# A change to a kernel

A Trainium2 kernel in raw Bass. Each change is traced through the code before it is run; then its result is given, and at the end why.

## The inputs

From the reference program:

~~~python
kernel_name = 'mk_conv_preact_d1_conv_nchw256_f5c960'
_drawn_inputs = setup_inputs
def setup_inputs(seed: int = 0):
    np.random.seed(seed)
    _w = jnp.asarray
    def _rec_inputs():
        import jax
        import jax.numpy as jnp
        _gk = jax.random.key(seed)
        x = -0.0003482 + 1 * jax.random.normal(jax.random.fold_in(_gk, 1), (8, 256, 96, 96), jnp.float32)
        return x
    x = _rec_inputs()
    def _L0_conv_setup():
        import jax, jax.numpy as jnp
        import numpy as np
        NUM_HEADS = 8
        DIM_HEAD_QK = 32
        DIM_HEAD_V = 32
        BLOCK = 8
        HALO = 3
        WIN = BLOCK + 2 * HALO
        SCALE = DIM_HEAD_QK ** (-0.5)
        def rel_logits_1d(q, rel_k, permute_mask):
            N, H, W, d = q.shape
            rel_size = rel_k.shape[0]
            win = (rel_size + 1) // 2
            x = jnp.einsum('nhwd,rd->nhwr', q, rel_k)
            x = x.reshape(N * H, W, rel_size)
            x = jnp.pad(x, ((0, 0), (0, 0), (0, 1))).reshape(N * H, -1)
            x = jnp.pad(x, ((0, 0), (0, rel_size - W)))
            x = x.reshape(N * H, W + 1, rel_size)[:, :W, win - 1:]
            x = jnp.broadcast_to(x.reshape(N, H, 1, W, win), (N, H, win, W, win))
            return jnp.transpose(x, permute_mask)
        def pos_embed_rel(q, height_rel, width_rel):
            BH, NB, HW, d = q.shape
            qb = q.reshape(-1, BLOCK, BLOCK, d)
            rel_w = rel_logits_1d(qb, width_rel, (0, 1, 3, 2, 4))
            rel_h = rel_logits_1d(jnp.swapaxes(qb, 1, 2), height_rel, (0, 3, 1, 4, 2))
            return (rel_h + rel_w).reshape(BH, NB, HW, WIN * WIN)
        key = jax.random.key(seed)
        k1, k2, k3, k4, k5 = jax.random.split(key, 5)
        dim = 256
        std = dim ** (-0.5)
        x = jax.random.normal(k1, (8, 256, 96, 96), dtype=jnp.float32)
        q_weight = jax.random.normal(k2, (256, 256), dtype=jnp.float32) * std
        kv_weight = jax.random.normal(k3, (512, 256), dtype=jnp.float32) * std
        height_rel = jax.random.normal(k4, (2 * WIN - 1, DIM_HEAD_QK), dtype=jnp.float32) * SCALE
        width_rel = jax.random.normal(k5, (2 * WIN - 1, DIM_HEAD_QK), dtype=jnp.float32) * SCALE
        return {'x': x, 'q_weight': q_weight, 'kv_weight': kv_weight, 'height_rel': height_rel, 'width_rel': width_rel}
    _L0_conv_all = _L0_conv_setup()
    _L0_conv_in = {k: v for k, v in _L0_conv_all.items() if k in ('q_weight', 'kv_weight', 'height_rel', 'width_rel', )}
    del _L0_conv_all
    return {
        "x": x,
        "L0_conv_q_weight": _L0_conv_in["q_weight"],
        "L0_conv_kv_weight": _L0_conv_in["kv_weight"],
        "L0_conv_height_rel": _L0_conv_in["height_rel"],
        "L0_conv_width_rel": _L0_conv_in["width_rel"],
    }
def setup_inputs(seed=0):
    import zlib
    import numpy as np
    out = dict(_drawn_inputs(seed))
    spreads = {}
    factors = {}
    for name, (base, spread) in spreads.items():
        noise = np.random.default_rng([zlib.crc32(name.encode()), seed]).standard_normal(out[name].shape)
        drawn = base * np.exp(spread * noise) if base else spread * noise
        out[name] = jnp.asarray(drawn.astype(out[name].dtype))
    for name, factor in factors.items():
        out[name] = (out[name] * factor).astype(out[name].dtype)
    return out
~~~

## The kernel

This version passes the check below. Parts that the changes do not touch are left out, as marked.

~~~python
import numpy as np
import concourse.bass as bass
from concourse import mybir
from contextlib import ExitStack
F32 = mybir.dt.float32
F16 = mybir.dt.float16
ACT = mybir.ActivationFunctionType
ALU = mybir.AluOpType
AX = mybir.AxisListType
P = 128
IMGS, CH, SIDE = 8, 256, 96
HEADS, DH = 8, 32
BLOCK, HALO = 8, 3
WIN = BLOCK + 2 * HALO
KEYS = WIN * WIN
NQ = BLOCK * BLOCK
NB = SIDE // BLOCK
STRIPS = IMGS * NB
HALVES = CH // P
GROUPS = 2
PAIRS = 2
STEPS = GROUPS * NB
ROWS = 16
COLS = 104
VTILES = COLS // BLOCK
CHUNK = 6 * NQ
# ... lines 27 to 36 stand in the diff
    with ctx:
        def sb(name, shape, dt):
            return ctx.enter_context(nc.sbuf_tensor(name, shape, dt))
        def pb(name):
            return ctx.enter_context(nc.psum_tensor(name, [P, 512], F32))
        def sem(name):
            return ctx.enter_context(nc.semaphore(name))
        xraw = sb("xraw", [P, 2, HALVES, WIN * SIDE], F32)
        xs = sb("xs", [P, 2, 2, HALVES, COLS, ROWS], F16)
        xn = sb("xn", [P, WIN * SIDE], F32)
# ... lines 47 to 53 stand in the diff
        pt = sb("pt", [P, 2, 2, 2, PAIRS, P], F16)
        negmax = sb("negmax", [P, 2, PAIRS], F32)
        sums = sb("sums", [P, 2, BATCH, PAIRS], F32)
        rinv = sb("rinv", [P, BATCH, PAIRS], F32)
        osb = sb("osb", [P, NB, GROUPS * PAIRS, DH], F32)
        ostage = sb("ostage", [P, HALVES, BLOCK, SIDE], F32)
        w_hl = sb("w_hl", [P, 3, 2, HALVES, CH], F16)
        r_hl = sb("r_hl", [P, 2, CLASSES, P], F16)
        onehot = sb("onehot", [P, KEYS], F16)
        ident = sb("ident", [P, P], F32)
        mean8 = sb("mean8", [P, P], F32)
        table = sb("table", [P, STRIPS + 2, TAB], F32)
        cur = sb("cur", [P, TAB], F32)
        bst = sb("bst", [P, HALVES, 2 * NB, 6], F32)
# ... lines 68 to 81 stand in the diff
        zeros_set = sem("zeros_set")
        stat_in = [sem("stat_in0"), sem("stat_in1")]
        stat_used = sem("stat_used")
        w_scaled = sem("w_scaled")
        w_hi = sem("w_hi")
        w_lo = sem("w_lo")
        dve_step = sem("dve_step")
        pool_step = sem("pool_step")
        passed = sem("passed")
        moments = sem("moments")
        averaged = sem("averaged")
        rooted = sem("rooted")
# ... lines 94 to 105 stand in the diff
        pt_done = sem("pt_done")
        pt_hi = sem("pt_hi")
        pt_lo = sem("pt_lo")
        pv_done = sem("pv_done")
        o_out = sem("o_out")
# ... lines 111 to 117 stand in the diff
            for i, w in enumerate((wq, wk, wv)):
                sp.dma_start(wraw[:, i, :], w.rearrange("p h c -> p (h c)")).then_inc(const_in, 16)
            sp.dma_start(onehot[:], onehot_c).then_inc(const_in, 16)
            sp.dma_start(ident[:], ident_c).then_inc(const_in, 16)
            sp.dma_start(mean8[:], mean8_c).then_inc(const_in, 16)
            sp.wait_ge(rel_zero, 1)
            for h in range(4):
                dst = rraw[DH * h:DH * h + DH]
                sp.dma_start(dst[:, 0:BLOCK, DH * h + WIN:DH * h + 2 * WIN], relw).then_inc(const_in, 16)
                sp.dma_start(dst[:, BLOCK:CLASSES, DH * h:DH * h + WIN], relh).then_inc(const_in, 16)
            def load_rows(dst_par, b, n, row0, rows, done):
                sp.dma_start(xraw[:, dst_par, :, 0:rows * SIDE],
                             x[b, :, :, bass.ds(BLOCK * n + row0, rows), :]
                             .rearrange("p h r w -> p h (r w)")).then_inc(done, 16)
# ... lines 132 to 158 stand in the diff
        @block.gpsimd
        def _(pool):
            nc.gpsimd.memset(qdiag[:].rearrange("p g s m r q -> p (g s m r q)"), 0.0).then_inc(zeros_set, 1)
            nc.gpsimd.memset(bdiag[:].rearrange("p g s m r q -> p (g s m r q)"), 0.0).then_inc(zeros_set, 1)
# ... lines 163 to 168 stand in the diff
                pool.wait_ge(x_in[par], loads)
                pool.sem_inc(passed, 1)
                pool.sem_clear(pool_step)
                nc.gpsimd.tensor_copy(cur[:].unsqueeze(1), table[:, bass.ds(t, 1), :]).then_inc(pool_step, 1)
                pool.wait_ge(pool_step, 1)
                done = 1
                for h in range(HALVES):
                    for kind, (r0, r1) in enumerate(((0, HALO), (HALO, HALO + BLOCK), (HALO + BLOCK, WIN))):
                        e = 4 * kind + 2 * h
                        nc.gpsimd.tensor_scalar(xn[:, r0 * SIDE:r1 * SIDE], xraw[:, par, h, r0 * SIDE:r1 * SIDE],
                                                cur[:, e:e + 1], cur[:, e + 1:e + 2], ALU.mult, ALU.add)\
                            .then_inc(pool_step, 1)
                        done += 1
                    pool.wait_ge(pool_step, done)
                    src = xn[:].rearrange("p (r c) -> p r c", c=SIDE)
                    hi = xs[:, par, 0, h, HALO:HALO + SIDE, 0:WIN].rearrange("p c r -> p r c")
                    lo = xs[:, par, 1, h, HALO:HALO + SIDE, 0:WIN].rearrange("p c r -> p r c")
                    nc.gpsimd.tensor_copy(hi, src).then_inc(pool_step, 1)
                    done += 1
                    pool.wait_ge(pool_step, done)
                    nc.gpsimd.tensor_tensor(lo, src, hi, ALU.subtract).then_inc(pool_step, 1)
                    done += 1
                    pool.wait_ge(pool_step, done)
                pool.sem_inc(xs_ready, 1)
            for k in range(2):
                normalise(k, k, 16)
            with pool.Fori(0, IMGS) as b:
# ... lines 196 to 206 stand in the diff
            return xs[:, par, hl, h, c0:c0 + 48, HALO:HALO + BLOCK]
        def kview(par, hl, h, c):
            c0 = HALO + KCOLS * c
            return xs[:, par, hl, h, c0:c0 + KCOLS, 0:WIN]
# ... lines 211 to 224 stand in the diff
                        for ws, ms in PASSES:
                            src = qnat[:, c, ms, :]
                            dst = tps[:, 0:CHUNK]
                            if cls < BLOCK:
                                v, o = (a.rearrange("p (m j i) -> p m j i", i=BLOCK, j=BLOCK)[:, :, cls, :]
                                        for a in (src, dst))
                            else:
                                v, o = (a.rearrange("p (a i) -> p a i", i=BLOCK)[:, :, cls - BLOCK]
                                        for a in (src, dst))
                            mm = nc.tensor.matmul(o, r_hl[:, ws, cls, :], v, start=first,
                                                  stop=(cls == CLASSES - 1 and ws == 1), skip_group_check=True)
                            first = False
                else:
                    w = 0 if kind == "q" else 1
                    n = 0
                    for h in range(HALVES):
                        for ws, ms in PASSES:
                            if kind == "q":
                                v, cols = qview(par, ms, h, c), CHUNK
                            else:
                                v, cols = kview(par, ms, h, c), KCOLS * WIN
# ... lines 246 to 254 stand in the diff
                        tile = xs[:, par, ws, h, BLOCK * m:BLOCK * m + BLOCK, :].rearrange("p c r -> p (c r)")
# ... lines 256 to 268 stand in the diff
                        nc.tensor.matmul(o, qdiag[:, g, ws, m, r, :],
                                         kimg[:, g, ms, BLOCK * m:BLOCK * m + WIN, :],
                                         start=(n == 0), stop=False)
                    for ws in range(2):
                        mm = nc.tensor.matmul(o, bdiag[:, g, ws, m, r, :], onehot[:],
                                              start=False, stop=(ws == 1))
                mm.then_inc(s_done, 1)
            def turn(s, q):
# ... lines 277 to 296 stand in the diff
                    n = 0
# ... lines 298 to 304 stand in the diff
            def finish(bt, batches, fins):
                pe.wait_ge(o_out, batches)
                pe.wait_ge(res_done, fins)
                for j in range(BATCH):
                    m = BATCH * bt + j
# ... lines 310 to 380 stand in the diff
                if not isinstance(q, int):
                    act.wait_ge(pt_done, q - 1)
                if batches is not None:
                    act.wait_ge(o_out, batches)
                for r in range(PAIRS):
                    e = nc.scalar.activation(prob[:, buf, r, 0:WIN, 0:WIN],
                                             scores[buf][:, KEYS * r:KEYS * r + KEYS]
                                             .rearrange("p (c r) -> p c r", r=WIN), ACT.Exp, bias=negmax[:, buf, r:r + 1],
                                             accum_out=sums[:, (s // BATCH) % 2, m % BATCH, r:r + 1])
                e.then_inc(exp_done, 1)
            def high(s, q):
# ... lines 392 to 429 stand in the diff
            def settle(ins):
# ... lines 431 to 437 stand in the diff
            dve.wait_ge(w_scaled, 1)
            dve.wait_ge(w_hi, 1)
            nc.vector.tensor_tensor(w_hl[:, :, 1, :, :].rearrange("p w h c -> p w (h c)"), wraw,
# ... lines 441 to 447 stand in the diff
                    dve.wait_ge(stat_in[n % 2], b * (8 * NB) + 16 * (n // 2 + 1))
                    for h in range(HALVES):
                        for c in range(2):
# ... lines 451 to 457 stand in the diff
                st.then_inc(dve_step, 1)
                dve.wait_ge(dve_step, b * 2 + 1)
                nc.vector.tensor_copy(mvall[:, bass.ds(b, 1), :, :], mv[:].unsqueeze(1)).then_inc(dve_step, 1)
                dve.wait_ge(dve_step, b * 2 + 2)
            own[0] = 2 * IMGS
            means = mvall[:].rearrange("p b h s -> p (b h) s")[:, :, 0]
            varis = mvall[:].rearrange("p b h s -> p (b h) s")[:, :, 1]
            nc.vector.tensor_copy(stat[:, 0, :], means).then_inc(moments, 1)
            dve.wait_ge(averaged, 1)
            settle(nc.vector.tensor_copy(stat[:, 2, :], fps[:, 0:16]))
            settle(nc.vector.tensor_tensor(stat[:, 3, :], means, stat[:, 2, :], ALU.subtract))
            settle(nc.vector.tensor_tensor(stat[:, 3, :], stat[:, 3, :], stat[:, 3, :], ALU.mult))
            nc.vector.tensor_tensor(stat[:, 1, :], varis, stat[:, 3, :], ALU.add).then_inc(moments, 1)
            dve.wait_ge(averaged, 2)
            nc.vector.tensor_scalar(stat[:, 4, :], fps[:, 16:32], EPS, None, ALU.add).then_inc(moments, 1)
            dve.wait_ge(rooted, 1)
            settle(nc.vector.reciprocal(stat[:, 3, :], stat[:, 5, :]))
            settle(nc.vector.tensor_tensor(stat[:, 5, :], stat[:, 3, :], stat[:, 3, :], ALU.mult))
            settle(nc.vector.tensor_tensor(stat[:, 5, :], stat[:, 5, :], stat[:, 4, :], ALU.mult))
            settle(nc.vector.tensor_scalar(stat[:, 5, :], stat[:, 5, :], -0.5, 1.5, ALU.mult, ALU.add))
            settle(nc.vector.tensor_tensor(stat[:, 3, :], stat[:, 3, :], stat[:, 5, :], ALU.mult))
            settle(nc.vector.scalar_tensor_tensor(out=stat[:, 1, :], in0=stat[:, 2, :], scalar=-1.0,
                                                  in1=stat[:, 3, :], op0=ALU.mult, op1=ALU.mult))
            settle(nc.vector.memset(table[:].rearrange("p t e -> p (t e)"), 0.0))
            for b in range(IMGS):
                for e in range(2):
                    src = stat[:, 3 if e == 0 else 1, 2 * b:2 * b + 2]
                    for kind in range(3):
                        dst = table[:, NB * b:NB * b + NB, 4 * kind + e:4 * kind + e + 3:2]
                        first, last = (1 if kind == 0 else 0), (NB - 1 if kind == 2 else NB)
                        settle(nc.vector.tensor_copy(dst[:, first:last, :],
                                                     src.unsqueeze(1).to_broadcast([P, last - first, 2])))
            nc.vector.memset(negmax[:].rearrange("p a b -> p (a b)"), 0.0).then_inc(table_set, 1)
            dve.wait_ge(zeros_set, 5)
# ... lines 492 to 519 stand in the diff
                nc.vector.tensor_reduce(negmax[:, buf, :],
                                        scores[buf][:, 0:PAIRS * KEYS].rearrange("p (r k) -> p r k", r=PAIRS),
                                        axis=AX.X, op=ALU.max, negate=True).then_inc(max_done, 1)
            def low(s, q):
                buf = s % 2
                dve.wait_ge(pt_hi, q + 1)
                lo_of(pt[:, buf, 1, :, :, :].rearrange("p t r c -> p (t r c)"), ptps[buf][:, :],
# ... lines 527 to 533 stand in the diff
                    p0 = NQ * half_
                    src = ops[p0:p0 + NQ, :].rearrange("p (m r c) -> p m r c", m=BATCH, r=PAIRS)[
                        :, :, :, DH * half_:DH * half_ + DH]
                    ins = nc.vector.tensor_tensor(
                        osb[p0:p0 + NQ, BATCH * bt:BATCH * bt + BATCH, PAIRS * g:PAIRS * g + PAIRS, :], src,
                        rinv[p0:p0 + NQ, :, :].unsqueeze(3).to_broadcast([NQ, BATCH, PAIRS, DH]), ALU.mult)
                ins.then_inc(o_out, 1)
                return steps + 1
# ... lines 542 to 548 stand in the diff
                    xr = xraw[:, par, h, HALO * SIDE:(HALO + BLOCK) * SIDE]\
                        .rearrange("p (i c) -> p i c", c=SIDE)[:, :, c0:c0 + BATCH * BLOCK]\
                        .rearrange("p i (m j) -> p i m j", j=BLOCK)
                    dst = ostage[:, h, :, c0:c0 + BATCH * BLOCK].rearrange("p i (m j) -> p i m j", j=BLOCK)
                    ins = nc.vector.tensor_tensor(dst, src, xr, ALU.add)
# ... lines 554 to 596 stand in the diff
    x = np.asarray(x)
    q_w, kv_w = np.asarray(L0_conv_q_weight), np.asarray(L0_conv_kv_weight)
    h_rel, w_rel = np.asarray(L0_conv_height_rel), np.asarray(L0_conv_width_rel)
    xp = np.zeros((IMGS, P, HALVES, SIDE + 2 * HALO, SIDE), np.float32)
    xp[:, :, :, HALO:HALO + SIDE] = x.reshape(IMGS, 4, 2, DH, SIDE, SIDE).transpose(0, 1, 3, 2, 4, 5)\
        .reshape(IMGS, P, HALVES, SIDE, SIDE)
    def lay(w):
        return np.ascontiguousarray(w.reshape(CH, 4, 2, DH).transpose(1, 3, 2, 0).reshape(P, HALVES, CH))
    kv = kv_w.reshape(HEADS, 2, DH, CH)
    windows = np.arange(WIN)[None, :] + (WIN - 1) - np.arange(BLOCK)[:, None]
    arrays = {
        "x": xp,
        "wq": lay(q_w),
        "wk": lay(kv[:, 0].reshape(CH, CH)),
        "wv": lay(kv[:, 1].reshape(CH, CH)),
        "relw": np.ascontiguousarray(w_rel[windows].transpose(2, 0, 1)),
        "relh": np.ascontiguousarray(h_rel[windows].transpose(2, 0, 1)),
    }
    oh = np.zeros((4, DH, WIN, WIN), np.float16)
# ... lines 616 to 624 left out
    out = nc.dram_tensor("out_x", (IMGS, P, HALVES, SIDE, SIDE), F32, kind="ExternalOutput").ap()
# ... lines 626 to 628 left out
    return np.ascontiguousarray(got.reshape(IMGS, 4, DH, 2, SIDE, SIDE).transpose(0, 1, 3, 2, 4, 5)
                                .reshape(IMGS, CH, SIDE, SIDE))
~~~

## The check

Each version is built for the chip and then run in the instruction-level simulator with its race detector on. The run must end, and the outputs must be finite and agree with the reference within bounds. A version can fail by a data race, a semaphore race, a deadlock, NaN or inf, wrong values, a read of memory that it has not written, or a refusal by the build. The simulator fills memory that was never written with NaN and refuses most reads of bytes that still belong to an earlier tile. The race detector takes semaphore waits and drains, with what follows from them, as order. Queue order serves between TensorE's matmuls and transposes, except in the row-tile case below; on another engine it does not order a compute instruction's write after an earlier compute instruction's read, whatever the distance. It also counts as data races, when nothing orders them, two engines on one PSUM bank and 32-partition quadrant, reads included; two matmuls from different row tiles of one tiling mode into one bank and quadrant; and two Pool instructions in which different Q7 cores both read or both write the same 16 partitions, the cores being counted from each operand's start partition. A wait on an engine's compute instruction covers its earlier compute instructions. Most reads of SBUF or PSUM bytes last written under another tensor's name are refused, padding included.

## Change 1, to the kernel above

~~~diff
--- before.py
+++ after.py
@@ -27,10 +27,24 @@
 KCOLS = 32
 TASKS = [("q", 0), ("k", 0), ("q", 1), ("k", 1), ("b", 0), ("k", 2), ("b", 1)]
 NT = len(TASKS)
+def projections():
+    plan = [[] for _ in range(STEPS)]
+    for k in range(NT):
+        plan[k].append(("t", k))
+        plan[NB + k].append(("t", k))
+    free = [NT + k for k in range(NB - NT)] + [NB + k for k in range(5)] + [NB + NT, NB + NT + 1, NB + NT + 2]
+    for v, step in enumerate(free):
+        plan[step].append(("v", v))
+    return plan
 BATCH = 4
 CLASSES = 2 * BLOCK
 SCALE = float(DH) ** -0.5
 EPS = 1e-5
+PLAN = projections()
+PROJ = sum(map(len, PLAN))
+AHEAD = NT + VTILES
+VX_STEP = NT
+assert PROJ == 2 * NT + VTILES
 TAB = 12
 def build(nc, x, wq, wk, wv, relw, relh, onehot_c, ident_c, mean8_c, out):
     ctx = ExitStack()
@@ -47,7 +61,7 @@
         kimg = sb("kimg", [P, GROUPS, 2, COLS, WIN], F16)
         qdiag = sb("qdiag", [P, GROUPS, 2, NB, PAIRS, 2 * NQ], F16)
         bdiag = sb("bdiag", [P, GROUPS, 2, NB, PAIRS, 2 * NQ], F16)
-        vt = sb("vt", [P, 2, VTILES, CH], F16)
+        vt = sb("vt", [P, 2, 2, VTILES, CH], F16)
         qnat = sb("qnat", [P, 2, 2, CHUNK], F16)
         bnat = sb("bnat", [P, 2, 2, CHUNK], F16)
         prob = sb("prob", [P, 2, PAIRS, ROWS, ROWS], F32)
@@ -68,14 +82,14 @@
         mv = sb("mv", [P, HALVES, 2], F32)
         mvall = sb("mvall", [P, IMGS, HALVES, 2], F32)
         stat = sb("stat", [P, 6, IMGS * HALVES], F32)
-        rraw = sb("rraw", [P, CLASSES, P], F32)
-        wraw = vt[:, 0, :, :].rearrange("p m c -> p (m c)").bitcast(F32)[:, 0:3 * HALVES * CH]\
-            .rearrange("p (w c) -> p w c", w=3)
+        wraw, rraw = (vt[:, k].rearrange("p s m c -> p (s m c)").bitcast(F32)[:, 0:n]
+                      for k, n in enumerate((3 * HALVES * CH, CLASSES * P)))
+        wraw = wraw.rearrange("p (w c) -> p w c", w=3)
+        rraw = rraw.rearrange("p (k c) -> p k c", k=CLASSES)
         scores = [pb("scores0"), pb("scores1")]
         ptps = [pb("ptps0"), pb("ptps1")]
         ops = pb("ops")
-        tps = pb("tps")
-        vps = pb("vps")
+        proj = [pb("proj0"), pb("proj1")]
         fps = pb("fps")
         const_in = sem("const_in")
         rel_zero = sem("rel_zero")
@@ -94,12 +108,9 @@
         table_set = sem("table_set")
         x_in = [sem("x_in0"), sem("x_in1")]
         xs_ready = sem("xs_ready")
-        task_done = sem("task_done")
-        task_hi = sem("task_hi")
-        task_lo = sem("task_lo")
-        v_done = sem("v_done")
-        v_hi = sem("v_hi")
-        v_lo = sem("v_lo")
+        proj_done = sem("proj_done")
+        proj_hi = sem("proj_hi")
+        proj_lo = sem("proj_lo")
         s_done = sem("s_done")
         max_done = sem("max_done")
         exp_done = sem("exp_done")
@@ -111,7 +122,9 @@
         fin_done = sem("fin_done")
         res_done = sem("res_done")
         out_sem = sem("out_sem")
+        stage_free = sem("stage_free")
         N_CONST = 16 * (6 + 8)
+        HEAD = 1
         block = ctx.enter_context(nc.Block())
         @block.sync
         def _(sp):
@@ -132,27 +145,27 @@
             with sp.Fori(0, IMGS) as b:
                 for n in range(NB):
                     if n >= 2:
-                        sp.wait_ge(stat_used, b * NB + (n - 1))
+                        sp.wait_ge(stat_used, b * NB + (n - 1 + HEAD))
                     else:
-                        sp.wait_ge(stat_used, b * NB)
+                        sp.wait_ge(stat_used, b * NB + HEAD)
                     load_rows(n % 2, b, n, HALO, BLOCK, stat_in[n % 2])
-            sp.wait_ge(stat_used, STRIPS)
+            sp.wait_ge(stat_used, STRIPS + HEAD)
             for n in range(2):
                 load_rows(n, 0, n, 0, WIN, x_in[n])
             with sp.Fori(0, IMGS - 1) as b:
                 with sp.Fori(0, NB // 2 - 1) as n2:
                     for k in range(2):
-                        sp.wait_ge(res_done, b * (3 * NB) + n2 * 6 + 3 * (k + 1))
+                        sp.wait_ge(res_done, b * (3 * NB) + n2 * 6 + (3 * (k + 1) + HEAD))
                         load_rows(k, b, n2 * 2 + (k + 2), 0, WIN, x_in[k])
                 for k in range(2):
-                    sp.wait_ge(res_done, b * (3 * NB) + 3 * (NB - 2 + k + 1))
+                    sp.wait_ge(res_done, b * (3 * NB) + (3 * (NB - 2 + k + 1) + HEAD))
                     load_rows(k, b + 1, k, 0, WIN, x_in[k])
             with sp.Fori(0, NB // 2 - 1) as n2:
                 for k in range(2):
-                    sp.wait_ge(res_done, n2 * 6 + (3 * NB * (IMGS - 1) + 3 * (k + 1)))
+                    sp.wait_ge(res_done, n2 * 6 + (3 * NB * (IMGS - 1) + 3 * (k + 1) + HEAD))
                     load_rows(k, IMGS - 1, n2 * 2 + (k + 2), 0, WIN, x_in[k])
             for k in range(2):
-                sp.wait_ge(res_done, 3 * (STRIPS - 2 + k + 1))
+                sp.wait_ge(res_done, 3 * (STRIPS - 2 + k + 1) + HEAD)
                 load_rows(k, 0, k, 0, WIN, x_in[k])
             for k in range(2):
                 sp.wait_ge(x_in[k], 16 * (STRIPS // 2 + 1))
@@ -163,6 +176,7 @@
             nc.gpsimd.memset(xs[:].rearrange("p k s h c r -> p (k s h c r)"), 0.0).then_inc(zeros_set, 1)
             nc.gpsimd.memset(kimg[:].rearrange("p g s c r -> p (g s c r)"), 0.0).then_inc(zeros_set, 1)
             nc.gpsimd.memset(prob[:].rearrange("p a b c r -> p (a b c r)"), 0.0).then_inc(zeros_set, 1)
+            pool.sem_inc(stage_free, HEAD)
             pool.wait_ge(zeros_set, 5)
             pool.wait_ge(table_set, 1)
             def normalise(par, t, loads):
@@ -196,11 +210,13 @@
                 with pool.Fori(0, NB // 2) as n2:
                     for k in range(2):
                         t = pool.snap(b * NB + n2 * 2 + k)
-                        pool.wait_ge(res_done, t * 3 + 3)
+                        pool.wait_ge(res_done, t * 3 + (3 + HEAD))
                         pool.dma_start(out[b, :, :, bass.ds(n2 * (2 * BLOCK) + BLOCK * k, BLOCK), :],
                                        ostage[:]).then_inc(out_sem, 16)
-                        pool.wait_ge(task_done, t * (2 * NT) + 2 * NT)
+                        pool.wait_ge(proj_done, t * PROJ + (AHEAD + NT))
                         normalise(k, t + 2, b * (8 * NB) + n2 * 16 + 32)
+                        pool.wait_ge(out_sem, t * 16 + 16)
+                        pool.sem_inc(stage_free, 1)
             pool.wait_ge(out_sem, 16 * STRIPS)
         def qview(par, hl, h, c):
             c0 = HALO + 48 * c
@@ -211,14 +227,20 @@
         PASSES = ((0, 0), (0, 1), (1, 0))
         @block.tensor
         def _(pe):
+            pe.sem_inc(pv_done, HEAD)
             pe.wait_ge(const_in, N_CONST)
             pe.wait_ge(moments, 1)
             nc.tensor.matmul(fps[:, 0:16], mean8[:], stat[:, 0, :], start=True, stop=True).then_inc(averaged, 1)
             pe.wait_ge(moments, 2)
             nc.tensor.matmul(fps[:, 16:32], mean8[:], stat[:, 1, :], start=True, stop=True).then_inc(averaged, 1)
+            def bank_of(p):
+                number, bank = p
+                if not isinstance(number, int) or number >= 2:
+                    pe.wait_ge(proj_lo, number - 1)
+                return proj[bank]
             def task(k, g, par, idx):
                 kind, c = TASKS[k]
-                pe.wait_ge(task_lo, idx)
+                tps = bank_of(idx)
                 if kind == "b":
                     first = True
                     for cls in range(CLASSES):
@@ -246,9 +268,9 @@
                             mm = nc.tensor.matmul(tps[:, 0:cols], w_hl[:, w, ws, h, P * g:P * g + P], v,
                                                   start=(n == 0), stop=(n == 5))
                             n += 1
-                mm.then_inc(task_done, 1)
+                mm.then_inc(proj_done, 1)
             def values(m, par, idx):
-                pe.wait_ge(v_lo, idx)
+                vps = bank_of(idx)
                 n = 0
                 for h in range(HALVES):
                     for ws, ms in PASSES:
@@ -256,13 +278,13 @@
                         mm = nc.tensor.matmul(vps[:, 0:CH], tile, w_hl[:, 2, ms, h, :],
                                               start=(n == 0), stop=(n == 5))
                         n += 1
-                mm.then_inc(v_done, 1)
+                mm.then_inc(proj_done, 1)
             def score(s, q, half):
                 g, m, buf = s // NB, s % NB, s % 2
                 if q is not None:
                     pe.wait_ge(exp_done, q - 1)
                 if m == 0:
-                    pe.wait_ge(task_lo, half)
+                    pe.wait_ge(proj_lo, half)
                 for r in range(PAIRS):
                     o = scores[buf][:, KEYS * r:KEYS * r + KEYS]
                     for n, (ws, ms) in enumerate(PASSES):
@@ -277,20 +299,18 @@
                 buf = s % 2
                 pe.wait_ge(exp_done, q + 1)
                 if not isinstance(q, int) or q >= 2:
-                    pe.wait_ge(pt_lo, q - 1)
+                    pe.wait_ge(pt_lo, q - 1 + HEAD)
                 for tile in range(2):
                     for r in range(PAIRS):
                         c = (tile * PAIRS + r) * P
                         keys = prob[:, buf, r, BLOCK * tile:BLOCK * tile + BLOCK, :].rearrange("p c r -> p (c r)")
                         mm = nc.tensor.transpose(ptps[buf][:, c:c + P], keys, ident[:])
                 mm.then_inc(pt_done, 1)
-            def weigh(s, q, vcount):
+            def weigh(s, q, par, batches):
                 g, m, buf = s // NB, s % NB, s % 2
-                pe.wait_ge(pt_lo, q + 1)
-                if g == 0:
-                    pe.wait_ge(v_lo, vcount)
+                pe.wait_ge(pt_lo, q + (1 + HEAD))
                 if m % BATCH == 0:
-                    pe.wait_ge(o_out, q_batches(q, s))
+                    pe.wait_ge(o_out, batches)
                 for r in range(PAIRS):
                     o = ops[:, (m % BATCH * PAIRS + r) * 64:(m % BATCH * PAIRS + r) * 64 + 64]
                     c = 64 * (PAIRS * g + r)
@@ -298,7 +318,7 @@
                     for tile in range(2):
                         for ws, ms in PASSES:
                             mm = nc.tensor.matmul(o, pt[:, buf, ws, tile, r, :],
-                                                  vt[:, ms, m + tile, c:c + 64],
+                                                  vt[:, par, ms, m + tile, c:c + 64],
                                                   start=(n == 0), stop=(n == 5))
                             n += 1
                 mm.then_inc(pv_done, 1)
@@ -310,71 +330,70 @@
                     mm = nc.tensor.transpose(fps[:, P * j:P * j + P],
                                              osb[:, m, :, :].rearrange("p r d -> p (r d)"), ident[:])
                 mm.then_inc(fin_done, 1)
-            strip = {}
-            def q_batches(q, s):
-                return strip["batches"] + s // BATCH
             pe.wait_ge(zeros_set, 5)
             pe.wait_ge(w_lo, 2)
             pe.wait_ge(xs_ready, 1)
             for k in range(NT):
-                task(k, 0, 0, k)
+                task(k, 0, 0, (k, k % 2))
             for m in range(VTILES):
-                values(m, 0, m)
-            score(0, None, NT)
-            score(1, None, NT)
+                values(m, 0, (NT + m, (NT + m) % 2))
+            score(0, None, AHEAD)
+            score(1, None, AHEAD)
             turn(0, 0)
             with pe.Fori(0, STRIPS // 2) as t2:
                 q0 = pe.snap(t2 * (2 * STEPS))
-                k0 = pe.snap(t2 * (4 * NT) + NT)
-                v0 = pe.snap(t2 * (2 * VTILES) + VTILES)
+                p0 = pe.snap(t2 * (2 * PROJ) + AHEAD)
                 b0 = pe.snap(t2 * 12)
                 f0 = pe.snap(t2 * 6)
                 x0 = pe.snap(t2 * 2)
+                n = 0
                 for k in range(2):
-                    strip["batches"] = b0 + 6 * k
                     for s in range(STEPS):
                         q = q0 + (STEPS * k + s)
-                        s2 = (s + 2) % STEPS
-                        score(s2, q + 2, k0 + (2 * NT * k + (NT if s2 == NB else 2 * NT)))
                         turn((s + 1) % STEPS, q + 1)
-                        if s == NB:
+                        if s == 0:
+                            pe.wait_ge(proj_lo, p0 + n)
+                        weigh(s, q, k, b0 + (6 * k + s // BATCH + HEAD))
+                        written = PROJ * k + sum(map(len, PLAN[:max(s - 1, 0)]))
+                        score((s + 2) % STEPS, q + 2, p0 + written)
+                        if s == VX_STEP:
                             pe.wait_ge(xs_ready, x0 + (k + 2))
-                        if s % NB < NT:
-                            if s < NB:
-                                task(s, 1, k, k0 + (2 * NT * k + s))
+                        for what, j in PLAN[s]:
+                            p = (p0 + n, (AHEAD + n) % 2)
+                            if what == "v":
+                                values(j, 1 - k, p)
+                            elif s < NB:
+                                task(j, 1, k, p)
                             else:
-                                task(s - NB, 0, 1 - k, k0 + (2 * NT * k + NT + s - NB))
-                        weigh(s, q, v0 + (VTILES * (k - 1) + s + 2))
-                        if s >= NB:
-                            values(s - NB, 1 - k, v0 + (VTILES * k + s - NB))
-                        if s == STEPS - 1:
-                            values(NB, 1 - k, v0 + (VTILES * k + NB))
+                                task(j, 0, 1 - k, p)
+                            n += 1
                         if s in (16, 20):
                             bt = (s - 16) // 4
-                            finish(bt, b0 + (6 * k + 4 + bt), f0 + (3 * k + bt))
-                    finish(2, b0 + (6 * k + 6), f0 + (3 * k + 2))
+                            finish(bt, b0 + (6 * k + 4 + bt + HEAD), f0 + (3 * k + bt + HEAD))
+                    finish(2, b0 + (6 * k + 6 + HEAD), f0 + (3 * k + 2 + HEAD))
         @block.scalar
         def _(act):
             act.wait_ge(w_scaled, 1)
             nc.scalar.activation(w_hl[:, :, 0, :, :].rearrange("p w h c -> p w (h c)"), wraw, ACT.Copy)\
                 .then_inc(w_hi, 1)
-            nc.scalar.activation(r_hl[:, 0, :, :], rraw[:], ACT.Copy).then_inc(w_hi, 1)
+            nc.scalar.activation(r_hl[:, 0, :, :], rraw, ACT.Copy).then_inc(w_hi, 1)
             act.wait_ge(moments, 3)
             nc.scalar.activation(stat[:, 5, :], stat[:, 4, :], ACT.Sqrt).then_inc(rooted, 1)
-            def task(k, g, idx):
+            def task(k, g, p):
                 kind, c = TASKS[k]
-                act.wait_ge(task_done, idx + 1)
+                tps = proj[p[1]]
+                act.wait_ge(proj_done, p[0] + 1)
                 if kind == "k":
                     c0 = HALO + KCOLS * c
                     nc.scalar.activation(kimg[:, g, 0, c0:c0 + KCOLS, :],
                                          tps[:, 0:KCOLS * WIN].rearrange("p (c r) -> p c r", r=WIN),
-                                         ACT.Copy).then_inc(task_hi, 1)
+                                         ACT.Copy).then_inc(proj_hi, 1)
                 else:
                     dst = qnat if kind == "q" else bnat
-                    nc.scalar.activation(dst[:, c, 0, :], tps[:, 0:CHUNK], ACT.Copy).then_inc(task_hi, 1)
-            def values(m, idx):
-                act.wait_ge(v_done, idx + 1)
-                nc.scalar.activation(vt[:, 0, m, :], vps[:, 0:CH], ACT.Copy).then_inc(v_hi, 1)
+                    nc.scalar.activation(dst[:, c, 0, :], tps[:, 0:CHUNK], ACT.Copy).then_inc(proj_hi, 1)
+            def values(m, par, p):
+                act.wait_ge(proj_done, p[0] + 1)
+                nc.scalar.activation(vt[:, par, 0, m, :], proj[p[1]][:, 0:CH], ACT.Copy).then_inc(proj_hi, 1)
             def expo(s, q, batches):
                 buf, m = s % 2, s % NB
                 act.wait_ge(max_done, q + 1)
@@ -392,38 +411,37 @@
                 buf = s % 2
                 act.wait_ge(pt_done, q + 1)
                 if not isinstance(q, int):
-                    act.wait_ge(pv_done, q - 1)
+                    act.wait_ge(pv_done, q - 1 + HEAD)
                 nc.scalar.activation(pt[:, buf, 0, :, :, :].rearrange("p t r c -> p (t r c)"),
                                      ptps[buf][:, :], ACT.Copy).then_inc(pt_hi, 1)
             act.wait_ge(zeros_set, 5)
             act.wait_ge(w_lo, 2)
             for k in range(NT):
-                task(k, 0, k)
+                task(k, 0, (k, k % 2))
             for m in range(VTILES):
-                values(m, m)
+                values(m, 0, (NT + m, (NT + m) % 2))
             expo(0, 0, None)
             expo(1, 1, None)
             high(0, 0)
             with act.Fori(0, STRIPS // 2) as t2:
                 q0 = act.snap(t2 * (2 * STEPS))
-                k0 = act.snap(t2 * (4 * NT) + NT)
-                v0 = act.snap(t2 * (2 * VTILES) + VTILES)
+                p0 = act.snap(t2 * (2 * PROJ) + AHEAD)
                 b0 = act.snap(t2 * 12)
+                n = 0
                 for k in range(2):
                     for s in range(STEPS):
                         q = q0 + (STEPS * k + s)
+                        high((s + 1) % STEPS, q + 1)
+                        for what, j in PLAN[s - 1] if s else ():
+                            p = (p0 + n, (AHEAD + n) % 2)
+                            if what == "v":
+                                values(j, 1 - k, p)
+                            else:
+                                task(j, 1 if s - 1 < NB else 0, p)
+                            n += 1
                         new = (s + 2) % BATCH == 0
-                        expo((s + 2) % STEPS, q + 2, b0 + (6 * k + (s + 2) // BATCH - 1) if new else None)
-                        high((s + 1) % STEPS, q + 1)
-                        if s % NB < NT:
-                            if s < NB:
-                                task(s, 1, k0 + (2 * NT * k + s))
-                            else:
-                                task(s - NB, 0, k0 + (2 * NT * k + NT + s - NB))
-                        if s >= NB:
-                            values(s - NB, v0 + (VTILES * k + s - NB))
-                        if s == STEPS - 1:
-                            values(NB, v0 + (VTILES * k + NB))
+                        expo((s + 2) % STEPS, q + 2,
+                             b0 + (6 * k + (s + 2) // BATCH - 1 + HEAD) if new else None)
         @block.vector
         def _(dve):
             own = [0]
@@ -431,7 +449,9 @@
                 own[0] += 1
                 ins.then_inc(dve_step, 1)
                 dve.wait_ge(dve_step, own[0])
-            nc.vector.memset(rraw[:], 0.0).then_inc(rel_zero, 1)
+            for done in (stat_used, pt_lo, o_out, res_done):
+                dve.sem_inc(done, HEAD)
+            nc.vector.memset(rraw, 0.0).then_inc(rel_zero, 1)
             dve.wait_ge(const_in, N_CONST)
             dve.wait_ge(rel_zero, 1)
             nc.vector.tensor_scalar(wraw[:, 1, :], wraw[:, 1, :], SCALE, None, ALU.mult).then_inc(w_scaled, 1)
@@ -441,7 +461,7 @@
                                     w_hl[:, :, 0, :, :].rearrange("p w h c -> p w (h c)"), ALU.subtract)\
                 .then_inc(w_lo, 1)
             dve.wait_ge(w_hi, 2)
-            nc.vector.tensor_tensor(r_hl[:, 1, :, :], rraw[:], r_hl[:, 0, :, :], ALU.subtract).then_inc(w_lo, 1)
+            nc.vector.tensor_tensor(r_hl[:, 1, :, :], rraw, r_hl[:, 0, :, :], ALU.subtract).then_inc(w_lo, 1)
             half = BLOCK * SIDE // 2
             with dve.Fori(0, IMGS) as b:
                 for n in range(NB):
@@ -451,7 +471,7 @@
                             st = nc.vector.bn_stats(bst[:, h, 2 * n + c, :],
                                                     xraw[:, n % 2, h, half * c:half * c + half])
                     st.then_inc(stat_used, 1)
-                dve.wait_ge(stat_used, b * NB + NB)
+                dve.wait_ge(stat_used, b * NB + (NB + HEAD))
                 dve.sem_inc(passed, 1)
                 for h in range(HALVES):
                     st = nc.vector.bn_aggr(mv[:, h, :], bst[:, h, :, :])
@@ -492,28 +512,28 @@
             step0 = own[0]
             def lo_of(dst, src, hi):
                 return nc.vector.tensor_tensor(dst, src, hi, ALU.subtract)
-            def task(k, g, idx, steps):
+            def task(k, g, p, steps):
                 kind, c = TASKS[k]
-                dve.wait_ge(task_hi, idx + 1)
+                tps = proj[p[1]]
+                dve.wait_ge(proj_hi, p[0] + 1)
                 if kind == "k":
                     c0 = HALO + KCOLS * c
                     lo_of(kimg[:, g, 1, c0:c0 + KCOLS, :],
                           tps[:, 0:KCOLS * WIN].rearrange("p (c r) -> p c r", r=WIN),
-                          kimg[:, g, 0, c0:c0 + KCOLS, :]).then_inc(task_lo, 1)
-                    return steps
+                          kimg[:, g, 0, c0:c0 + KCOLS, :]).then_inc(proj_lo, 1)
+                    return
                 nat, diag = (qnat, qdiag) if kind == "q" else (bnat, bdiag)
                 lo_of(nat[:, c, 1, :], tps[:, 0:CHUNK], nat[:, c, 0, :]).then_inc(dve_step, 1)
                 dve.wait_ge(dve_step, steps + 1)
                 for h in range(4):
-                    p0 = DH * h
+                    d0 = DH * h
                     ins = nc.vector.tensor_copy(
-                        diag[p0:p0 + DH, g, :, 6 * c:6 * c + 6, h // 2, NQ * (h % 2):NQ * (h % 2) + NQ],
-                        nat[p0:p0 + DH, c, :, :].rearrange("p s (m q) -> p s m q", q=NQ))
-                ins.then_inc(task_lo, 1)
-                return steps + 1
-            def values(m, idx):
-                dve.wait_ge(v_hi, idx + 1)
-                lo_of(vt[:, 1, m, :], vps[:, 0:CH], vt[:, 0, m, :]).then_inc(v_lo, 1)
+                        diag[d0:d0 + DH, g, :, 6 * c:6 * c + 6, h // 2, NQ * (h % 2):NQ * (h % 2) + NQ],
+                        nat[d0:d0 + DH, c, :, :].rearrange("p s (m q) -> p s m q", q=NQ))
+                ins.then_inc(proj_lo, 1)
+            def values(m, par, p):
+                dve.wait_ge(proj_hi, p[0] + 1)
+                lo_of(vt[:, par, 1, m, :], proj[p[1]][:, 0:CH], vt[:, par, 0, m, :]).then_inc(proj_lo, 1)
             def maxima(s, q):
                 buf = s % 2
                 dve.wait_ge(s_done, q + 1)
@@ -527,7 +547,7 @@
                       pt[:, buf, 0, :, :, :].rearrange("p t r c -> p (t r c)")).then_inc(pt_lo, 1)
             def outputs(s, q, steps):
                 g, bt = s // NB, (s % NB) // BATCH
-                dve.wait_ge(pv_done, q + 1)
+                dve.wait_ge(pv_done, q + (1 + HEAD))
                 nc.vector.reciprocal(rinv[:], sums[:, (s // BATCH) % 2, :, :]).then_inc(dve_step, 1)
                 dve.wait_ge(dve_step, steps + 1)
                 for half_ in range(2):
@@ -542,7 +562,7 @@
             def residual(bt, par, idx, stored):
                 dve.wait_ge(fin_done, idx + 1)
                 if stored is not None:
-                    dve.wait_ge(out_sem, stored)
+                    dve.wait_ge(stage_free, stored)
                 c0 = BATCH * bt * BLOCK
                 for h in range(HALVES):
                     src = fps[:].rearrange("p (m h j i) -> p h i m j", m=BATCH, h=HALVES, j=BLOCK)[:, h]
@@ -554,43 +574,42 @@
                 ins.then_inc(res_done, 1)
             st = step0
             for k in range(NT):
-                st = task(k, 0, k, st)
+                task(k, 0, (k, k % 2), st)
+                st += TASKS[k][0] != "k"
             for m in range(VTILES):
-                values(m, m)
+                values(m, 0, (NT + m, (NT + m) % 2))
             maxima(0, 0)
             maxima(1, 1)
             low(0, 0)
             per = 8 + 6
             with dve.Fori(0, STRIPS // 2) as t2:
                 q0 = dve.snap(t2 * (2 * STEPS))
-                k0 = dve.snap(t2 * (4 * NT) + NT)
-                v0 = dve.snap(t2 * (2 * VTILES) + VTILES)
+                p0 = dve.snap(t2 * (2 * PROJ) + AHEAD)
                 d0 = dve.snap(t2 * (2 * per))
                 f0 = dve.snap(t2 * 6)
-                o0 = dve.snap(t2 * 32)
+                o0 = dve.snap(t2 * 2)
+                n, d = 0, st
                 for k in range(2):
-                    n = st + per * k
                     for s in range(STEPS):
                         q = q0 + (STEPS * k + s)
+                        if s % BATCH == BATCH - 1:
+                            outputs(s, q, d0 + d)
+                            d += 1
                         maxima((s + 2) % STEPS, q + 2)
                         low((s + 1) % STEPS, q + 1)
-                        if s % NB < NT:
-                            kk = s % NB
-                            idx = k0 + (2 * NT * k + (kk if s < NB else NT + kk))
-                            task(kk, 1 if s < NB else 0, idx, d0 + n)
-                            n += TASKS[kk][0] != "k"
-                        if s % BATCH == BATCH - 1:
-                            outputs(s, q, d0 + n)
+                        for what, j in PLAN[s - 1] if s else ():
+                            p = (p0 + n, (AHEAD + n) % 2)
+                            if what == "v":
+                                values(j, 1 - k, p)
+                            else:
+                                task(j, 1 if s - 1 < NB else 0, p, d0 + d)
+                                d += TASKS[j][0] != "k"
                             n += 1
-                        if s >= NB:
-                            values(s - NB, v0 + (VTILES * k + s - NB))
-                        if s == STEPS - 1:
-                            values(NB, v0 + (VTILES * k + NB))
-                        if s in (16, 20):
-                            bt = (s - 16) // 4
-                            residual(bt, k, f0 + (3 * k + bt), o0 + 16 * k if bt == 0 else None)
+                        if s in (17, 21):
+                            bt = (s - 17) // 4
+                            residual(bt, k, f0 + (3 * k + bt), o0 + (k + HEAD) if bt == 0 else None)
                     residual(2, k, f0 + (3 * k + 2), None)
-                    assert n == st + per * (k + 1)
+                    assert n == PROJ * (k + 1) and d == st + per * (k + 1)
 def kernel(x, L0_conv_q_weight, L0_conv_kv_weight, L0_conv_height_rel, L0_conv_width_rel):
     import concourse.bacc as bacc
     from concourse.bass_utils import run_bass_kernel_spmd as run
~~~

### Trace

1. Hunks in order.
- `projections()` and `PLAN`, `PROJ`, `AHEAD`, `VX_STEP`: a shared schedule of tasks and values.
- `vt` gains a parity axis. `wraw` and `rraw` become fp32 views of `vt[:, 0]` and `vt[:, 1]`.
- PSUM `tps`/`vps` become `proj0`/`proj1`. Six semaphores become `proj_done`, `proj_hi`, `proj_lo`.
- `stage_free` is new. `HEAD = 1` is pre-added to `stat_used`, `pt_lo`, `o_out`, `res_done`, `pv_done`, `stage_free`.
- SP: thresholds move by HEAD.
- Pool: `proj_done` wait, then a late `out_sem` wait and `sem_inc(stage_free, 1)`.
- PE: `bank_of`, and the order turn, weigh, score, projections.
- ACT and DVE: projections of `PLAN[s - 1]` at step s. DVE: outputs first, residuals at s = 17, 21.

2. Plan by hand. NT=7, NB=12, STEPS=24, VTILES=13. Tasks sit at steps 0..6 and 12..18. `free` is 7..11, 12..16, 19..21, which is 13 entries. PROJ = 27 and AHEAD = 20. `PLAN[22]` and `PLAN[23]` are empty, so handling `PLAN[s - 1]` for s=1..23 loses nothing. In steps 12..16 the task is appended before the value, and all three engines iterate the same list.

3. Space and views. One parity of `vt` is 2*13*256 = 6656 fp16 = 3328 fp32. `wraw` needs 1536 and `rraw` 2048, so both fit in disjoint halves. `vt` grows by 13312 bytes and `rraw` drops 8192. The listed tensors add to about 190 KB per partition, against about 208 KiB usable by the Trainium skill's SBUF page. PSUM is 2+2+1+2+1 = 8 banks, exactly all.

4. Are raw weights overwritten before their last read? `rraw` is fully memset, SP waits `rel_zero`, and DVE waits `const_in` N_CONST. ACT waits `w_scaled`, which follows. Its last readers increment `w_lo` to 2. ACT executes `act.wait_ge(w_lo, 2)` before any `values`, and DVE's own values follow `proj_hi`. Every access goes under the name `vt`. No early overwrite exists.

5. Bank turnover. `bank_of` waits `proj_lo >= number - 1`, so projections 0..number-2 are fully read by ACT and DVE. Bank is `(AHEAD + n) % 2`, while p0 = 54*t2 + 20 is even, so the bank equals the parity of the number. Projection N reuses the bank of N-2, which is finished. ACT on N+1 and DVE on N are in different banks. ACT on N+2 needs PE N+2, which needs `proj_lo` to cover N. Numbers 0 and 1 have no predecessor.

6. Bias tasks read `qnat`. "b",0 is index 4 and needs index 0; its wait covers index 2 at least. "b",1 is index 6 and needs index 2, covered up to 4. In the second half values are interleaved, which only widens the gap. Overwriting `qnat` hi or lo in the next group comes after `proj_hi`/`proj_done`, behind a PE wait that covers the old diagonal copies. That also orders DVE's own write after its earlier read, which queue order would not.

7. Score inputs. At s=10, `score(12)` waits p0 + len(PLAN[:9]) = p0+9, so all seven g=1 tasks are included. At s=22, `score(0)` waits through PLAN[:21], which includes the tasks ending at step 18. For k=1, 27 is added. g=0 images are rewritten from step 12 while their last reader `score(11)` is at PE step 9. g=1 images are rewritten from step 0 after `score(23)` at step 21 of the preceding strip. `proj_done` covers earlier matmuls.

8. `vt` parity. Strip t weighs `vt[:, k]`; at s=0 PE waits `proj_lo >= 27t + 20`, i.e. every value of strip t. New values go into `1 - k`, last read by strip t-1's weigh, which precedes the projection matmul ACT waits for. At t=0 the prologue filled parity 0 and `values(j, 1, ...)` fills parity 1, over `rraw` long after step 4's waits.

9. `xs` turnover. Pool waits `proj_done >= 27t + 27`: the prologue's 20, 27 per earlier strip and the seven g=1 tasks, the last readers of `xs[k]` for strip t. Values for strip t were made one strip before. PE at step 7 waits `xs_ready >= t+2`; two initial normalisations plus iteration t-1's give exactly that. Values in steps 7..11 come after this wait. `xraw` reload follows `res_done`, with normalisation ahead of it through `xs_ready`.

10. HEAD arithmetic. `turn` of q+1 waits `pt_lo >= q+1`, meaning q real increments, so low(q-1) is done. `weigh` waits q+2, so low(q) is done. `high` of q+1 waits `pv_done >= q+1`, so weigh(q-1) is done. `outputs` waits q+2. All printed `res_done`, `o_out` and `stat_used` waits carry HEAD. Could a head increment race? Each is issued by the engine whose later instructions increment that semaphore, ahead of them in its stream, so no threshold has two alternative suppliers.

11. `dve_step`. Per strip there are 6 outputs and 8 non-k tasks, 14 = `per`. `d` advances at each in execution order, and the prologue adds 4 to `st`. Both assertions hold: n = 27(k+1), d = st + 14(k+1). `rinv` reuse is ordered by the next batch's weigh waiting on `o_out`, then `pv_done`.

12. Staging. Residual 0 of strip t waits `stage_free >= t+1`, which is HEAD plus t stores. Pool increments only after `out_sem >= 16t+16`. For t=0 HEAD alone meets it, and nothing has been stored.

13. Sums and softmax buffers. At s=2 `expo(4)` waits 6t real batches, protecting the slot of batch 6t-1. At s=22 it waits 6t+5, covering batch 6t+4 in slot 0. `score` for q+2 waits `exp_done >= q+1`, and `expo` waits `pt_done >= q+1`.

14. Is there a cycle? PE step s: turn(s+1) needs expo from ACT step s-1; weigh(s) needs low(s) from DVE step s-1; score needs exp(s). ACT step s then needs turn, `PLAN[s-1]` matmuls and maxima(s+2). DVE at s=3 does outputs(3) after PE weigh(3), which does not need DVE step 3. At s=13 PE's second projection needs the last one of step 12, which DVE serves after maxima(15) and low(14), both issued earlier by PE. At s=16 finish(0) needs four batches, the fourth at DVE step 15. finish(1) needs residual 0 from step 17; finish(2) needs residual 1 from step 21. Pool's iteration t-1 needs nothing from strip t, so residual 0 is not stuck.

15. PE order moved weigh before score. Its `ops` writes at m%4=0 wait on all earlier batches, and the bank is not written again before DVE's outputs finish. In `finish` and `residual`, `fps` is written only after `res_done` and read after `fin_done`.

16. No fault has been found. The riskiest access is ACT and DVE reading `proj[bank]` while PE moves on; `pe.wait_ge(proj_lo, number - 1)` closes it. The next is the `vt` alias, closed by `act.wait_ge(w_lo, 2)`. The residual risk is in hidden lines and builder details. The forecast is that the version will pass.

Verdict before the run: it passes the check (chance of passing: 88 in 100).

### Result

The version passed the check.

## Why change 1 passed

A near version deadlocked:

~~~text
DeadlockException: Deadlock detected!
simulate(): machine quiescent with 27 timeline(s) still parked — deadlock:
  core 0 I-1281: parked on SemWait { wait: SyncWait { sync_type: semaphore, id: 121, ant_name: Some("proj_lo"), wait_mode: sem_ge_reg, wait_value: None, wait_reg: Some("PE_tmp_1278") }, receive_overhead_ns: 29 }
  core 0 I-3425: parked on SemWait { wait: SyncWait { sync_type: semaphore, id: 123, ant_name: Some("max_done"), wait_mode: sem_ge_reg, wait_value: None, wait_reg: Some("Activation_tmp_3422") }, receive_overhead_ns: 4 }
[cut]
~~~

From that version to this one (the hunks that bear on the fault; 6 others are left out):

~~~diff
--- before.py
+++ after.py
@@ -352,5 +355,6 @@
                             pe.wait_ge(proj_lo, p0 + n)
                         weigh(s, q, k, b0 + (6 * k + s // BATCH + HEAD))
-                        score((s + 2) % STEPS, q + 2, p0 + n)
+                        written = PROJ * k + sum(map(len, PLAN[:max(s - 1, 0)]))
+                        score((s + 2) % STEPS, q + 2, p0 + written)
                         if s == VX_STEP:
                             pe.wait_ge(xs_ready, x0 + (k + 2))
~~~

The place most easily broken is the wait before group 1's first score. At PE step 10, `score(12)` runs `pe.wait_ge(proj_lo, half)`. DVE handles `PLAN[s - 1]` at step s only after `maxima((s + 2) % STEPS, q + 2)`, so `PLAN[9]` is served at DVE step 10, behind `maxima(12)`, which needs `score(12)`.

The near version waited for `p0 + n`. For the first strip n is 10 there, which includes `PLAN[9]`: PE waits for DVE's tenth projection, DVE waits for `s_done`, and ACT's `expo(12)` waits for `max_done`. The message shows PE parked on `proj_lo` and ACT on `max_done`, which fits. Which step it stopped at is likely, not printed.

`written = PROJ * k + sum(map(len, PLAN[:max(s - 1, 0)]))` gives 9. `PLAN[8]` is served at DVE step 9, after `maxima(11)` and `low(10)`, both already fed. Nine still covers all seven group 1 tasks. At s = 22 it gives 26 instead of 27, leaving out the step 21 value. The rule, from the code: a wait may ask only for work the other engine reaches before it needs the waiter. The `stage_free` edits are not needed to explain this message; their separate effect is not run.

On a chip. No chip run of this version is shown, and a pass in the simulator leaves that open.

The trace in hindsight. The forecast was right. Step 7 came nearest: it recounted `p0 + len(PLAN[:9]) = p0+9` and showed that the count suffices, but not that DVE can reach it. Step 14, the cycle check, says "score needs exp(s)" and leaves out score's `proj_lo` wait at s = 10 and 22, the one that deadlocked the near version; its stated dependencies are correct. The pass settles the doubt about hidden lines and builder details in step 16 for the simulator check.

To carry over. When engines serve a shared work list one step late and behind another wait, check that each threshold is both large enough for the data and reachable before the waiter's next instruction is needed.
